# A change to a kernel

A Trainium2 kernel in raw Bass for eight cores. Each change is traced through the code before it is run; then its result is given, and at the end why.

## The inputs

From the reference program:

~~~python
kernel_name = 'mk_seq_postln_d1_jaxref_1024_4cdcf6'
def setup_inputs(seed: int = 0):
    np.random.seed(seed)
    _w = jnp.asarray
    def _L0_attn_setup():
        import jax, jax.numpy as jnp
        import numpy as np
        D_MODEL = 1024
        N_HEADS = 16
        def get_freqs(seq, n_dim):
            inv = 1.0 / 10000.0 ** (jnp.arange(0, n_dim, 2, dtype=jnp.float32) / n_dim)
            pos = jnp.arange(seq, dtype=jnp.float32)
            return pos[:, None] * inv[None, :]
        def rope(x, freq):
            xf = x.astype(jnp.float32)
            x1 = xf[..., 0::2]
            x2 = xf[..., 1::2]
            cos = jnp.cos(freq)[None, :, None, :]
            sin = jnp.sin(freq)[None, :, None, :]
            r1 = x1 * cos - x2 * sin
            r2 = x1 * sin + x2 * cos
            out = jnp.stack([r1, r2], axis=-1).reshape(x.shape)
            return out.astype(x.dtype)
        key = jax.random.key(seed)
        k1, k2, k3, k4, k5 = jax.random.split(key, 5)
        batch, seq = (2, 2048)
        x = jax.random.normal(k1, (batch, seq, D_MODEL), dtype=jnp.float16)
        scale = jnp.float16(0.02)
        qw = jax.random.normal(k2, (D_MODEL, D_MODEL), dtype=jnp.float16) * scale
        kw = jax.random.normal(k3, (D_MODEL, D_MODEL), dtype=jnp.float16) * scale
        vw = jax.random.normal(k4, (D_MODEL, D_MODEL), dtype=jnp.float16) * scale
        ow = jax.random.normal(k5, (D_MODEL, D_MODEL), dtype=jnp.float16) * scale
        return {'x': x, 'qw': qw, 'kw': kw, 'vw': vw, 'ow': ow}
    _L0_attn_in = _L0_attn_setup()
    def _L0_ffn_setup():
        import jax, jax.numpy as jnp
        import numpy as np
        H = 1024
        I = 4096
        E = 4
        LN_EPS = 1e-12
        def _layer_norm(x, gamma, beta, eps=LN_EPS):
            mu = jnp.mean(x, axis=-1, keepdims=True)
            var = jnp.mean(jnp.square(x - mu), axis=-1, keepdims=True)
            return (x - mu) * jax.lax.rsqrt(var + eps) * gamma + beta
        key = jax.random.key(seed)
        ks = jax.random.split(key, 8)
        B, S = (4, 512)
        scale = 0.02
        return {'hidden_states': jax.random.normal(ks[0], (B, S, H), jnp.float32), 'W_router': jax.random.normal(ks[1], (H, E), jnp.float32) * scale, 'W1': jax.random.normal(ks[2], (E, H, I), jnp.float32) * scale, 'b1': jax.random.normal(ks[3], (E, I), jnp.float32) * scale, 'Wo': jax.random.normal(ks[4], (I, H), jnp.float32) * scale, 'bo': jax.random.normal(ks[5], (H,), jnp.float32) * scale, 'ln_gamma': jnp.ones((H,), jnp.float32), 'ln_beta': jnp.zeros((H,), jnp.float32)}
    _L0_ffn_in = _L0_ffn_setup()
    _d = {
        "L0_attn_x": _L0_attn_in["x"],
        "L0_attn_qw": _L0_attn_in["qw"],
        "L0_attn_kw": _L0_attn_in["kw"],
        "L0_attn_vw": _L0_attn_in["vw"],
        "L0_attn_ow": _L0_attn_in["ow"],
        "L0_ffn_W_router": _L0_ffn_in["W_router"],
        "L0_ffn_W1": _L0_ffn_in["W1"],
        "L0_ffn_b1": _L0_ffn_in["b1"],
        "L0_ffn_Wo": _L0_ffn_in["Wo"],
        "L0_ffn_bo": _L0_ffn_in["bo"],
        "L0_ffn_ln_gamma": _L0_ffn_in["ln_gamma"],
        "L0_ffn_ln_beta": _L0_ffn_in["ln_beta"],
    }
    _x0 = _d["L0_attn_x"]
    _d["L0_attn_x"] = jax.random.normal(jax.random.fold_in(jax.random.key(seed), 1), (16, 2048, 1024), dtype=_x0.dtype)
    del _x0
    return _d
~~~

## The kernel

This version passes the check below. Parts that the changes do not touch are left out, as marked.

~~~python
import numpy as np
import concourse.bass as bass
import concourse.mybir as mybir
from concourse.bass_utils import run_bass_kernel_spmd
F32 = mybir.dt.float32
F16 = mybir.dt.float16
I32 = mybir.dt.int32
U8 = mybir.dt.uint8
AF = mybir.ActivationFunctionType
ALU = mybir.AluOpType
AX = mybir.AxisListType
D = 1024
S = 2048
NSEQ = 2
T = NSEQ * S
NT = T // 128
NH = 16
NCH = 8
TG = 512
NTG = S // TG
NP = NH // 2
NGR = NTG * NP
NE = 4
DFF = 4096
NIC = DFF // 128
SCALE = 1.0 / 32.0
MASKVAL = -60000.0
LN_EPS_OUT = 1e-5
LN_EPS_IN = 1e-12
NBIG = 16
NSMALL = 3
NB = NBIG + NSMALL
NST = 2 * NBIG + NSMALL
SLOTS = 128 * NST
CAP = 212832
FREE0 = 3072
# ... lines 37 to 39 left out
    def __init__(self, nc, base, lo, hi):
        self.nc, self.base, self.at, self.hi = nc, base, lo, hi
    def alloc(self, name, shape, dtype):
        per_part = int(np.prod(shape[1:])) * mybir.dt.size(dtype)
        h = self.nc.alloc_sbuf_tensor_at(name, list(shape), dtype, offset=self.base + self.at)
        self.at += (per_part + 31) // 32 * 32
        assert self.at <= self.hi, (name, self.at, self.hi)
        return h
def build():
    nc = bass.Bass("TRN2", target_bir_lowering=False)
    xT_d = nc.dram_tensor("xT", [D, T], F16, kind="ExternalInput").ap()
    xrows_d = nc.dram_tensor("xrows", [T, D], F16, kind="ExternalInput").ap()
    qw_d = nc.dram_tensor("qwq", [4, 128, NCH * 256], F16, kind="ExternalInput").ap()
    kw_d = nc.dram_tensor("kwq", [4, 128, NCH * 256], F16, kind="ExternalInput").ap()
    vw_d = nc.dram_tensor("vwh", [2, 128, NCH * 512], F16, kind="ExternalInput").ap()
    ow_d = nc.dram_tensor("oww", [D, D], F16, kind="ExternalInput").ap()
    wrb_d = nc.dram_tensor("wrb", [128, NE * D], F32, kind="ExternalInput").ap()
    w1_d = nc.dram_tensor("w1r", [NIC, 4, 128, 1024], F32, kind="ExternalInput").ap()
    b1_d = nc.dram_tensor("b1c", [128, 128], F32, kind="ExternalInput").ap()
    wo_d = nc.dram_tensor("wor", [NIC, 128, D], F32, kind="ExternalInput").ap()
    bo_d = nc.dram_tensor("bor", [128, D], F32, kind="ExternalInput").ap()
    gam_d = nc.dram_tensor("gamt", [128, D], F32, kind="ExternalInput").ap()
    bet_d = nc.dram_tensor("bett", [128, D], F32, kind="ExternalInput").ap()
    out_d = nc.dram_tensor("out", [T + SLOTS, D], F32, kind="ExternalOutput").ap()
    x1f_d = nc.dram_tensor("x1f", [T, D], F32, kind="Internal").ap()
    sums_d = nc.dram_tensor("sums", [2, 1024], F32, kind="Internal").ap()
    rec_d = nc.dram_tensor("recs", [2, 1024], F32, kind="Internal").ap()
    gd_d = nc.dram_tensor("gd", [NST, 128, NIC, 2, 128], F16, kind="Internal").ap()
# ... lines 68 to 70 left out
    cc_d = nc.inline_tensor(np.tile(np.cos(freq), (4, 1)).astype(np.float32), "cc_c")
    ss_d = nc.inline_tensor(np.tile(np.sin(freq), (4, 1)).astype(np.float32), "ss_c")
# ... lines 73 to 92 left out
    backing = nc.alloc_sbuf_tensor("backing", [128, CAP], U8)
    base = nc.lookup_mloc(backing).addr
    RP = Region(nc, base, 0, FREE0)
    attc_s = RP.alloc("attc", [128, 640], F16)
    id16_s, id64_s, mskt_s, mskq_s, ones_s = (attc_s[:, 128 * i:128 * i + 128] for i in range(5))
    id32_s = RP.alloc("id32", [128, 128], F32)
# ... lines 99 to 101 left out
    idg_s = RP.alloc("idg", [128, NST], I32)
    ids_s = RP.alloc("ids", [128, NST], I32)
# ... lines 104 to 108 left out
    RA = Region(nc, base, FREE0, E0)
    qT_s = [RA.alloc(f"qT{p}", [128, S], F16) for p in range(NP)]
    kT_s = [RA.alloc(f"kT{p}", [128, S], F16) for p in range(NP)]
    vp_s = RA.alloc("vp", [128, 12 * 1040], F16)
    vf_s = RA.alloc("vf", [128, 4 * 1040], F32)
    RX = Region(nc, base, E0, E1)
    xts_s = [RX.alloc("xts0", [128, NCH * TG], F16)]
    wqk_s = [[RX.alloc(f"w{n}0", [128, NCH * 256], F16) for n in "qk"]]
    wv_s = RX.alloc("wv", [128, NCH * 512], F16)
    rt1_s = RX.alloc("rt1", [128, 2 * TG], F32)
    rt2_s = RX.alloc("rt2", [128, 2 * TG], F32)
    vst_s = [RX.alloc(f"vst{i}", [128, 512], F16) for i in range(2)]
    RX = Region(nc, base, E1, CAP)
# ... lines 122 to 126 left out
    RE = Region(nc, base, E0, E1)
    e32_s = [RE.alloc(f"e32_{i}", [128, 1024], F32) for i in range(3)]
    ef_s = [RE.alloc(f"ef_{i}", [128, 1024], F32) for i in range(2)]
    ehi_s = [RE.alloc(f"ehi_{i}", [128, 1024], F16) for i in range(3)]
    elo_s = [RE.alloc(f"elo_{i}", [128, 1024], F16) for i in range(3)]
    crow_s = [RE.alloc(f"crow{i}", [65, TG], F16) for i in range(3)]
    RE = Region(nc, base, E1, CAP)
    raw_s = [RE.alloc(f"raw{i}", [65, 1024], F32) for i in range(3)]
    bc_s = RE.alloc("bc", [64, 1024], F32)
# ... lines 136 to 142 left out
    RF = Region(nc, base, FREE0, CAP)
# ... lines 144 to 151 left out
    X1 = RF.at
# ... lines 153 to 155 left out
    rows_s = [RF.alloc(f"rows{i}", [128, D], F32) for i in range(2)]
    G0 = RF.at
    gf_s = [RF.alloc(f"gf{i}", [128, 256], F32) for i in range(3)]
    gst_s = [RF.alloc(f"gst{i}", [128, 512], F16) for i in range(3)]
    b1b_s = RF.alloc("b1b", [128, NB * NIC], F32)
    RR = Region(nc, base, XL0, X1)
    wrb_s = RR.alloc("wrbs", [128, NE * D], F32)
    junk_s = [RR.alloc(f"junk{e}", [128, D], F32) for e in range(NE)]
    b1_s = RR.alloc("b1", [128, 128], F32)
    kc_s = RR.alloc("kc", [128, kc_np.shape[1]], F32)
    tri_s = RR.alloc("tri", [128, 256], F16)
    lg_s = RR.alloc("lg", [128, NT * NE], F32)
    ge_s = RR.alloc("ge", [128, NT * NE], F32)
    mx_s = RR.alloc("mx", [128, NT], F32)
    oh_s = RR.alloc("oh", [128, NT * NE], F32)
# ... lines 171 to 184 left out
    rh_s = RR.alloc("rh", [128, NT * 2 * NST], F16)
    idf_s = RR.alloc("idf", [128, 4 * NST], F32)
    b1w_s = RR.alloc("b1w", [128, NB * NIC], F32)
    RX = Region(nc, base, X0, XL0)
    xr_s = [RX.alloc(f"xr{i}", [128, D], F32) for i in range(4)]
    RW = Region(nc, base, X0, X1)
    woh_s = RW.alloc("woh", [128, NIC * D], F16)
    wol_s = RW.alloc("wol", [128, NIC * D], F16)
    y_s = [RW.alloc(f"y{i}", [128, D], F32) for i in range(2)]
# ... lines 194 to 196 left out
    gam_s, bet_s = [nc.alloc_sbuf_tensor_at(n, [128, D], F32,
                                            offset=base + X1 + 32768 + i * 4096)
                    for i, n in enumerate(("gams", "bets"))]
    bo_s = nc.alloc_sbuf_tensor_at("bos", [128, D], F32, offset=base + G0)
    PA = nc.alloc_psum_tensor("PA", [128, 2048], F32)
    PB = nc.alloc_psum_tensor("PB", [128, 1024], F32)
    PC = nc.alloc_psum_tensor("PC", [128, 1024], F32)
    def sem(name):
        return nc.alloc_semaphore(name=f"sem_{name}")
# ... lines 206 to 212 left out
    d_su, d_sl, d_rs, d_bc = sem("d_su"), sem("d_sl"), sem("d_rs"), sem("d_bc")
    d_x1st = [sem(f"d_x1st{i}") for i in range(2)]
    d_rc = sem("d_rc")
    d_xr = [sem(f"d_xr{i}") for i in range(4)]
    d_rows = [sem(f"d_rows{i}") for i in range(2)]
    d_slab = [sem(f"d_slab{i}") for i in range(2)]
    d_gst = [sem(f"d_gst{i}") for i in range(3)]
    d_gt = [[sem(f"d_gt{i}_{q}") for q in range(4)] for i in range(2)]
# ... lines 221 to 233 left out
    lg_v, oh_v, rank_t, bin_v, rh_v, id_t, id_v = (
        sem("lg_v"), sem("oh_v"), sem("rank_t"), sem("bin_v"), sem("rh_v"), sem("id_t"),
        sem("id_v"))
    tr_t, trh_s, trl_v = sem("tr_t"), sem("trh_s"), sem("trl_v")
# ... lines 238 to 240 left out
    xb_p, rb_p = sem("xb_p"), sem("rb_p")
# ... lines 242 to 245 left out
    def group(s, g):
        return s * NGR + g
    def n_units(g):
        return 4 * (g // NP) + 4
    def unit0(s, g):
        qg, p = g // NP, g % NP
        return s * 320 + NP * 2 * qg * (qg + 1) + p * n_units(g)
    def unit_cols(g, kt):
        return max(0, kt - 4 * (g // NP)) * 128
    def split(n):
        return n % 4 != 3
    def splits(n):
        return n + 1 - (n + 1) // 4
    def split_unit(a):
        return a // 3 * 4 + a % 3
    def v_tile(kt):
        k, v = (splits(kt) - 1, vp_s) if split(kt) else (kt // 4, vf_s)
        return v[:, k * 1040:(k + 1) * 1040]
    def both(t):
        return t[:, :].rearrange("p (h c) -> p h c", h=2)
    def chunk(g, i):
        return i - 4 if g % NP == 2 and g > NP and 4 <= i < 8 else None
    TASKS = [(g, k) for g in range(NGR) for k in range(n_units(g))]
    WHEN, LAST_AT = {}, {}
# ... lines 270 to 282 left out
    def ready(g, i, after):
        return [a for a, m in LAST_AT.items() if m == unit0(0, g) + i - after]
    def next_unit(g, i):
        return (g, i + 1) if i + 1 < n_units(g) else (g + 1, 0)
    def units():
        return [(g, i) for g in range(NGR) for i in range(n_units(g))]
    LAG = 3
    def kc(name):
        o, n = KO[name]
        return kc_s[:, o:o + n]
    def bin_tiles(b):
        return [2 * b, 2 * b + 1] if b < NBIG else [NBIG + b]
    def bin_cols(b):
        return (256 * b, 256) if b < NBIG else (256 * NBIG + 128 * (b - NBIG), 128)
    NG = NIC * NB
    def sync_prog(E):
        for dst, srcp in ((attc_s, att_d.ap()), (id32_s, id32_d.ap())):
            E.dma_start(out=dst[:], in_=srcp).then_inc(d_const, 16)
        def xts_load(s, tg):
            c = s * S + tg * TG
            E.dma_start(out=xts_s[tg][:].rearrange("p (d t) -> p d t", d=NCH),
                        in_=xT_d[:, c:c + TG].rearrange("(d p) t -> p d t", p=128)
                        ).then_inc(d_xts[tg], 16)
        def angles(tg):
            for dst, srcp in ((ccs_s, cc_d.ap()), (sss_s, ss_d.ap())):
                E.dma_start(out=dst[:, tg * TG:(tg + 1) * TG],
                            in_=srcp[:, tg * TG:(tg + 1) * TG]).then_inc(d_cs[tg], 16)
        def wqk_load(s, qd):
            if 4 * s + qd >= 2:
                E.wait_ge(proj_t, 32 * s + 8 * (qd - 1))
            for w, src in enumerate((qw_d, kw_d)):
                E.dma_start(out=wqk_s[qd % 2][w][:], in_=src[qd]).then_inc(d_wqk[qd % 2], 16)
        def first_loads(s):
            if s:
                E.wait_ge(pv_t, 320 * s)
            wqk_load(s, 0)
            xts_load(s, 0)
            E.dma_start(out=wv_s[:], in_=vw_d[0]).then_inc(d_wv, 16)
        def x1_out(s, k):
            for t in range(s * 16 + 4 * k, s * 16 + 4 * k + 4):
                E.wait_ge(x1_v, t + 1)
                E.dma_start(out=x1f_d[t * 128:(t + 1) * 128, :],
                            in_=z_s[t % 2][:]).then_inc(d_x1st[t % 2], 16)
        def rotated_out(s, qd, w):
            n = (s * 4 + qd) * 2 + w
            E.wait_ge(rope_v, 4 * (n + 1))
            for j in range(2):
                dst = (qT_s, kT_s)[w][2 * qd + j]
                for hh in range(2):
                    for eo in range(2):
                        r = 64 * j + 32 * hh
                        E.dma_start(out=dst[64 * hh + 32 * eo:64 * hh + 32 * eo + 32, :],
                                    in_=ro_s[w][r:r + 32, eo * S:(eo + 1) * S]
                                    ).then_inc(d_ro[w], 16)
        def sums_out(s, g):
            G = group(s, g)
            E.wait_ge(raw_k, G + 1)
            E.dma_start(out=sums_d[G % 2:G % 2 + 1, :], in_=raw_s[G % 3][64:65, :]).then_inc(d_su, 16)
            E.wait_ge(d_su, 16 * (G + 1))
            if G >= 2:
                E.wait_ge(rc_v, G - 1)
            E.dma_start(out=sm_in[G % 2][:],
                        in_=sums_d[G % 2:G % 2 + 1, :].rearrange("a (p c) -> (a p) c", c=8)
                        ).then_inc(d_sl, 16)
        def recips_back(s, g):
            G = group(s, g)
            E.wait_ge(rc_v, G + 1)
            E.dma_start(out=rec_d[G % 2:G % 2 + 1, :].rearrange("a (p c) -> (a p) c", c=8),
                        in_=sm_rc[G % 2][:]).then_inc(d_rs, 16)
            E.wait_ge(d_rs, 16 * (G + 1))
            if G:
                E.wait_ge(mul_p, G)
            E.dma_start(out=bc_s[:], in_=rec_d[G % 2:G % 2 + 1, :].broadcast_to([64, 1024])
                        ).then_inc(d_bc, 16)
        def residual_rows(s, k, half):
            for tt in (2 * half, 2 * half + 1):
                t = s * 16 + 4 * k + tt
                if t >= 2:
                    E.wait_ge(z_v, t - 1)
                E.dma_start(out=xrow_s[t % 2][:], in_=xrows_d[t * 128:(t + 1) * 128, :]
                            ).then_inc(d_xrow[t % 2], 16)
        for s in range(NSEQ):
            if s == 0:
                first_loads(0)
            else:
# ... lines 368 to 372 left out
                    xts_load(s, tg)
                angles(tg)
            wqk_load(s, 1)
            for qd in range(4):
                if qd in (1, 2):
                    rotated_out(s, qd - 1, 0)
                    rotated_out(s, qd - 1, 1)
                    wqk_load(s, qd + 1)
                if qd == 2:
                    E.wait_ge(vproj_t, 32 * s + 16)
                    E.dma_start(out=wv_s[:], in_=vw_d[1]).then_inc(d_wv, 16)
            for qd in (2, 3):
                rotated_out(s, qd, 0)
                rotated_out(s, qd, 1)
            E.wait_ge(vproj_t, 32 * (s + 1))
# ... lines 388 to 410 left out
        def w1_load(k):
            if k >= 2:
                E.wait_ge(sll_v, 2 * (k - 1))
            E.dma_start(out=stage_s[k % 2][:], in_=w1_d[k // 4, k % 4]).then_inc(d_slab[k % 2], 16)
        w1_load(0)
        w1_load(1)
        for t in range(NT):
            if t >= 4:
                E.wait_ge(lg_v, t - 3)
            E.dma_start(out=xr_s[t % 4][:],
                        in_=x1f_d[t * 128:(t + 1) * 128, :]).then_inc(d_xr[t % 4], 16)
        for k in range(2, NIC * 4):
            w1_load(k)
        def g_joint(q):
            last = (8 * q + 7) * NB + 1
            for i in range(3):
                E.wait_ge(d_gst[i], 16 * ((last - i) // 3 + 1))
            if q < 2:
                E.wait_ge(ff_t, NG if q else (NIC - 1) * NB)
            else:
                E.wait_ge(joint_t, q - 1)
            for st in range(4):
                E.dma_start(out=gt_s[q % 2][:, st * 2048:(st + 1) * 2048],
                            in_=gd_d[st, :, 8 * q:8 * q + 8].rearrange("p a h c -> p (a h c)")
                            ).then_inc(d_gt[q % 2][st], 16)
        def g_load(st):
# ... lines 437 to 442 left out
            else:
                E.wait_ge(y_t, max(4, st - 1))
            for q in range(4):
                E.dma_start(out=gt_s[st % 2][:, q * 2048:(q + 1) * 2048],
# ... lines 447 to 459 left out
        for st in range(4, NST):
            g_load(st)
    def pool_prog(E):
        def lows(s, g, kt):
            n = unit0(s, g) + kt
            if split(n):
                a = splits(n) - 1
                c0 = unit_cols(g, kt)
                E.wait_ge(exp_s, n + 1)
                E.wait_ge(hi_s, a + 1)
                if a >= 3:
                    E.wait_ge(pv_t, split_unit(a - 3) + 1)
                E.tensor_tensor(both(elo_s[a % 3])[:, :, c0:512], both(e32_s[a % 3])[:, :, c0:512],
                                both(ehi_s[a % 3])[:, :, c0:512], ALU.subtract).then_inc(lo_p, 1)
        def normalize(s, g, step):
            G, p = group(s, g), g % NP
            raw = raw_s[G % 3]
            if step == 0:
                E.wait_ge(d_bc, 16 * (G + 1))
                if G:
                    E.wait_ge(atl_p, G)
                E.tensor_tensor(t32_s[0:64, :], raw[0:64, 0:512], bc_s[:, 0:512], ALU.mult)
            elif step == 1:
                E.drain()
                E.tensor_tensor(t32_s[64:128, :], raw[0:64, 512:1024], bc_s[:, 512:1024],
                                ALU.mult).then_inc(mul_p, 1)
                E.wait_ge(mul_p, G + 1)
            elif step == 2:
                if g >= NP:
                    E.wait_ge(ow_t, s * 16 + 4 * (g // NP))
                E.tensor_copy(athi_s[p][:], t32_s[:]).then_inc(ath_p, 1)
            else:
                E.wait_ge(ath_p, G + 1)
                E.tensor_tensor(atlo_s[p][:], t32_s[:], athi_s[p][:],
                                ALU.subtract).then_inc(atl_p, 1)
        for s in range(NSEQ):
            E.wait_ge(vproj_t, 32 * (s + 1))
# ... lines 497 to 505 left out
                            normalize(s, a, step)
        def row_gather(st):
            E.indirect_dma_start(
                rows_s[st % 2][:], None, x1f_d[:, :],
                IndirectOffsetOnAxis(idg_s[:, st:st + 1], 0)).then_inc(d_rows[st % 2], 16)
        def bin_gather(b):
            for st in bin_tiles(b):
                if st >= 2:
                    E.wait_ge(tr_t, st - 1)
                row_gather(st)
        def g_store(ic, b):
            G = ic * NB + b
            t0, n = bin_tiles(b)[0], len(bin_tiles(b))
            E.wait_ge(gl_v, G + 1)
            E.dma_start(out=gd_d[t0:t0 + n, :, ic].rearrange("t p h c -> p t (h c)"),
                        in_=gst_s[G % 3][:, 0:256 * n].rearrange("p (t x) -> p t x", t=n)
                        ).then_inc(d_gst[G % 3], 16)
        E.wait_ge(id_v, 1)
        for i in range(2):
            E.wait_ge(d_x1st[i], 16 * 8 * NSEQ)
        bin_gather(0)
        bin_gather(1)
        for ic in range(NIC):
            for b in range(NB):
                if ic == 0 and b + 2 < NB:
                    bin_gather(b + 2)
                g_store(ic, b)
        for i in range(3):
            E.wait_ge(d_gst[i], 16 * ((NG - 1 - i) // 3 + 1))
        E.dma_start(out=bo_s[:], in_=bo_d).then_inc(d_bo, 16)
        E.wait_ge(ff_t, NG)
        E.wait_ge(d_tail, 32)
        E.wait_ge(d_bo, 16)
        def out_scatter(st):
            E.wait_ge(out_v, st + 1)
            E.indirect_dma_start(
                out_d[:, :], IndirectOffsetOnAxis(ids_s[:, st:st + 1], 0),
                y_s[st % 2][:], None).then_inc(d_out[st % 2], 16)
        for st in range(NST):
            if st >= 2:
                E.wait_ge(ty_v, st - 1)
            else:
                E.wait_ge(trl_v, NST)
            row_gather(st)
            E.wait_ge(d_rows[st % 2], 16 * ((NST - st % 2 + 1) // 2 + st // 2 + 1))
            if st >= 2:
                E.wait_ge(d_out[st % 2], 16 * (st // 2))
            E.tensor_tensor(y_s[st % 2][:], rows_s[st % 2][:], bo_s[:], ALU.add).then_inc(xb_p, 1)
            E.wait_ge(xb_p, st + 1)
            E.tensor_tensor(rows_s[st % 2][:], rows_s[st % 2][:], bet_s[:],
                            ALU.add).then_inc(rb_p, 1)
            if st:
                out_scatter(st - 1)
        out_scatter(NST - 1)
        for i in range(2):
            E.wait_ge(d_out[i], 16 * ((NST - i + 1) // 2))
    def tensor_prog(E):
        E.wait_ge(d_const, 16 * 2)
        def qk_task(s, qd, w, tg):
            u = s * 32 + qd * 8 + w * 4 + tg
            ps = PA[:, (u % 2) * 1024:(u % 2) * 1024 + 1024]
            if w == 0 and tg == 0:
                E.wait_ge(d_wqk[qd % 2], 32 * (2 * s + qd // 2 + 1))
            if qd == 0 and w == 0:
                E.wait_ge(d_xts[tg], 16 * (s + 1))
            if u >= 2:
                E.wait_ge(rope_rd, u - 1)
# ... lines 573 to 610 left out
        def shift_rows(s, g):
            G = group(s, g)
            E.wait_ge(negc_v, G + 1)
            if G:
                E.wait_ge(crow_k, 2 * G)
            for h in range(2):
                for j in range(4):
                    mm = E.matmul(PB[96:97, 512 * h + 128 * j:512 * h + 128 * j + 128],
                                  negc_s[:, 4 * h + j:4 * h + j + 1], id16_s,
                                  start=True, stop=True)
            mm.then_inc(crow_t, 1)
# ... lines 622 to 668 left out
        def values_back(s, g, i):
            while i < LAG and g > 0:
                g, i = g - 1, i + n_units(g - 1)
            if i >= LAG:
                values(s, g, i - LAG)
        def output_part(tt, ps, pairs):
            for c in pairs:
                for lo in range(2):
                    at = (atlo_s if lo else athi_s)[c][:, tt * 128:(tt + 1) * 128]
                    for jg in range(2):
                        mm = E.matmul(ps[:, jg * 512:(jg + 1) * 512], at,
                                      ow_s[:, c * D + jg * 512:c * D + (jg + 1) * 512],
                                      start=(c == 0 and lo == 0), stop=(c == NP - 1 and lo == 1))
            return mm
        def output_chunk(s, k, tt):
            t = s * 16 + 4 * k + tt
            if tt == 0:
                E.wait_ge(atl_p, group(s, NP * k) + NP)
                E.wait_ge(d_ow, 16 * (s + 1))
                E.wait_ge(mx_v, max(unit0(s, a) + b + 1 for a, b in WHEN[NP * k + 10, 3]))
            else:
                E.wait_ge(z_v, t)
            output_part(tt, PC, range(NP)).then_inc(ow_t, 1)
# ... lines 692 to 746 left out
        for t in range(NT):
            mm = E.matmul(PB[:, 0:2 * NST], ohl_s[:, t * 128:(t + 1) * 128],
                          rh_s[:, t * 2 * NST:(t + 1) * 2 * NST],
                          start=(t == 0), stop=(t == NT - 1))
        mm.then_inc(id_t, 1)
        E.wait_ge(id_v, 1)
        def bin_transposes(b):
            for st in bin_tiles(b):
                PX = (PB, PC)[st % 2]
                E.wait_ge(d_rows[st % 2], 16 * (st // 2 + 1))
                if st >= 2:
                    E.wait_ge(trl_v, st - 1)
                for c in range(NCH):
                    mm = E.transpose(PX[:, c * 128:(c + 1) * 128],
                                     rows_s[st % 2][:, c * 128:(c + 1) * 128], id32_s[:])
                mm.then_inc(tr_t, 1)
        held = []
        for b in range(NB):
            r = E.alloc_register(name=f"bin{b}")
            E.reg_load(r, bexp_s[0:1, b:b + 1])
            held.append(r)
        bin_transposes(0)
        for ic in range(NIC):
            ip = ic % 2
            E.wait_ge(slh_s, (ic + 1) * NCH)
            E.wait_ge(sll_v, (ic + 1) * NCH)
            for b in range(NB):
                G = ic * NB + b
# ... lines 775 to 803 left out
        def second(ps, g, ic):
            gh, gl = g[:, 0:128], g[:, 128:256]
            for j in (0, 512):
                E.matmul(ps[:, j:j + 512], gh, woh_s[:, ic * D + j:ic * D + j + 512],
                         start=(ic == 0), stop=False)
            for j in (0, 512):
                E.matmul(ps[:, j:j + 512], gh, wol_s[:, ic * D + j:ic * D + j + 512],
                         start=False, stop=False)
            for j in (0, 512):
                mm = E.matmul(ps[:, j:j + 512], gl, woh_s[:, ic * D + j:ic * D + j + 512],
                              start=False, stop=(ic == NIC - 1))
            return mm
        for ic in range(NIC):
# ... lines 817 to 827 left out
        for st in range(4, NST):
# ... lines 829 to 834 left out
    def scalar_prog(E):
# ... lines 836 to 858 left out
        def result_out(s, g):
            G = group(s, g)
            E.wait_ge(pv_t, unit0(s, g) + n_units(g))
            if G >= 3:
                E.wait_ge(mul_p, G - 2)
            E.activation(raw_s[G % 3][:], PB[0:65, :], AF.Copy).then_inc(raw_k, 1)
        def shift_out(s, g):
            G = group(s, g)
            E.wait_ge(crow_t, G + 1)
            for h in range(2):
                E.activation(crow_s[G % 3][64 * h:64 * h + 1, :],
                             PB[96:97, 512 * h:512 * h + 512], AF.Copy).then_inc(crow_k, 1)
        def layer_norm(s, k, tt):
            t = s * 16 + k * 4 + tt
            E.wait_ge(z_v, t + 1)
            E.activation(sq16a_s[:], z_s[t % 2][:], AF.Square, accum_out=vec_s[:, 10:11])
            E.mul(vec_s[:, 1:2], vec_s[:, 8:9], 1.0 / D)
            E.drain()
            E.square(vec_s[:, 2:3], vec_s[:, 1:2]).then_inc(ms_s, 1)
            E.wait_ge(var_v, t + 1)
            E.activation(vec_s[:, 4:5], vec_s[:, 3:4], AF.Sqrt, bias=eps5_s[:]).then_inc(rt_s, 1)
# ... lines 880 to 913 left out
        def w1_high(ic):
            if ic >= 2:
                E.wait_ge(ff_t, (ic - 1) * NB)
            for dc in range(NCH):
                k = ic * 4 + dc // 2
                E.wait_ge(d_slab[k % 2], 16 * (k // 2 + 1))
                E.activation(w1t_s[ic % 2][2 * dc][:],
                             stage_s[k % 2][:, dc % 2 * 512:dc % 2 * 512 + 512],
                             AF.Copy).then_inc(slh_s, 1)
        def high_rows(b):
            for st in bin_tiles(b):
                PX = (PB, PC)[st % 2]
                E.wait_ge(tr_t, st + 1)
                E.activation(xh_all[:, :, st * 128:(st + 1) * 128],
                             PX[:, :].rearrange("p (d c) -> p d c", c=128),
                             AF.Copy).then_inc(trh_s, 1)
        E.wait_ge(d_rc, 64)
        w1_high(0)
        E.wait_ge(lg_v, NT)
        high_rows(0)
        for ic in range(NIC):
            if ic + 1 < NIC and ic:
                w1_high(ic + 1)
            for b in range(NB):
                if ic == 0 and b + 1 < NB:
                    high_rows(b + 1)
                G = ic * NB + b
# ... lines 941 to 945 left out
                if G == 0:
                    E.wait_ge(bin_v, 1)
                E.activation(gf_s[G % 3][:, 0:n], PA[:, (G % 4) * 512:(G % 4) * 512 + n], AF.Gelu,
                             bias=b1b_s[:, b * NIC + ic:b * NIC + ic + 1]).then_inc(gel_s, 1)
# ... lines 950 to 960 left out
        for st in range(NST):
# ... lines 962 to 978 left out
    def route(E):
        def te(t):
            return t[:].rearrange("p (t e) -> p t e", e=NE)
        def per_e(ap):
            return ap.unsqueeze(1).broadcast_to([128, NT, NE])
        small = [sm_s[:, 4 * i:4 * i + 4] for i in range(40)]
        (n4, f4, r4, key, rank, top, fcum, fst, bpos, c4, q4, qcum, qst, u4, d4, f256, a256,
         delta) = small[:18]
        one = sm_s[:, 200:208]
        E.wait_ge(d_rc, 64)
        for t in range(NT):
            E.wait_ge(d_xr[t % 4], 16 * (t // 4 + 1))
            for e in range(NE):
                r = E.scalar_tensor_tensor(junk_s[e][:], xr_s[t % 4][:], 1.0,
                                           wrb_s[:, e * D:(e + 1) * D], ALU.mult, ALU.mult,
                                           accum_out=lg_s[:, t * NE + e:t * NE + e + 1])
            r.then_inc(lg_v, 1)
            E.drain()
        E.tensor_reduce(mx_s[:], te(lg_s), AX.X, ALU.max)
# ... lines 998 to 1091 left out
        E.tensor_tensor(rh4[:, :, 0, :], eq3,
                        kc("tile").unsqueeze(2).broadcast_to([128, NT, NST]), ALU.mult)
        E.tensor_scalar(rh4[:, :, 1, :], eq3, kc("p1"), None, ALU.mult).then_inc(rh_v, 1)
        be = be_s[:].rearrange("p (b e) -> p b e", e=NE)
        bw = bw_s[:].rearrange("p (b e) -> p b e", e=NE)
        def edges(lo, hi, first, last, got, wrk):
            n = hi - lo
            num = kc("bins")[:, lo:hi].unsqueeze(2).broadcast_to([128, n, NE])
            E.tensor_tensor(got[:, lo:hi], num, first.unsqueeze(1).broadcast_to([128, n, NE]),
                            ALU.is_ge)
            E.tensor_tensor(wrk[:, lo:hi], num, last.unsqueeze(1).broadcast_to([128, n, NE]),
                            ALU.is_lt)
            E.drain()
            E.tensor_tensor(got[:, lo:hi], got[:, lo:hi], wrk[:, lo:hi], ALU.mult)
            E.drain()
# ... lines 1107 to 1123 left out
        for e in range(NE):
# ... lines 1125 to 1128 left out
            if e:
                E.tensor_tensor(b1b_s[:], b1b_s[:], b1w_s[:], ALU.add)
                E.drain()
        E.drain().then_inc(bin_v, 1)
        v, w, a = idf_s[:, 0:NST], idf_s[:, NST:2 * NST], idf_s[:, 2 * NST:3 * NST]
        E.wait_ge(id_t, 1)
        E.tensor_copy(a, PB[:, NST:2 * NST])
        E.drain()
        E.scalar_tensor_tensor(v, PB[:, 0:NST], 128.0, a, ALU.mult, ALU.add)
        E.drain()
        E.scalar_tensor_tensor(w, v, 0.0, kc("past"), ALU.is_equal, ALU.mult)
        E.tensor_scalar(a, v, 1.0, 0.0, ALU.subtract, ALU.max)
        E.drain()
        E.scalar_tensor_tensor(v, v, -1.0, w, ALU.add, ALU.add)
        E.tensor_copy(idg_s[:], a)
        E.drain()
        E.tensor_copy(ids_s[:], v)
        E.drain().then_inc(id_v, 1)
    def vector_prog(E):
        E.memset(eps5_s[:], LN_EPS_OUT)
        E.memset(eps12_s[:], LN_EPS_IN).then_inc(k_eps, 1)
        E.wait_ge(d_const, 16 * 2)
        def rotate(s, qd, w, tg):
            u = s * 32 + qd * 8 + w * 4 + tg
            ps = both(PA[:, (u % 2) * 1024:(u % 2) * 1024 + 1024])
            cols = slice(tg * TG, (tg + 1) * TG)
            if qd == 0 and w == 0:
                E.wait_ge(d_cs[tg], 32 * (s + 1))
            E.wait_ge(proj_t, u + 1)
            E.tensor_tensor(both(rt1_s), ps, ccs_s[:, cols].unsqueeze(1).broadcast_to([128, 2, TG]),
                            ALU.mult)
            E.tensor_tensor(both(rt2_s), ps, sss_s[:, cols].unsqueeze(1).broadcast_to([128, 2, TG]),
                            ALU.mult).then_inc(rope_rd, 1)
            E.drain()
            n = (s * 4 + qd) * 2 + w
            if tg == 0 and s * 4 + qd:
                E.wait_ge(d_ro[w], 16 * 8 * (s * 4 + qd))
            E.tensor_tensor(ro_s[w][:, cols], rt1_s[:, 0:TG], rt2_s[:, TG:2 * TG], ALU.subtract)
            E.tensor_tensor(ro_s[w][:, S + tg * TG:S + (tg + 1) * TG], rt1_s[:, TG:2 * TG],
                            rt2_s[:, 0:TG], ALU.add).then_inc(rope_v, 1)
            E.drain()
        def max_part(s, g, k):
            qg = g // NP
            j, ch = k // (qg + 1), k % (qg + 1)
            w = 512 if ch < qg else 128 * (j + 1)
            n = unit0(s, g) + k
            E.wait_ge(mx_t, n + 1)
            E.tensor_reduce(mxc_s[g % 2][:].rearrange("p (h j c) -> p h j c", h=2, j=4)[:, :, j, ch],
                            both(PC)[:, :, 0:w], AX.X, ALU.max).then_inc(mx_v, 1)
        def max_all(s, g):
            G = group(s, g)
            E.drain()
            if G:
                E.wait_ge(crow_t, G)
            E.tensor_reduce(negc_s[:].rearrange("p (h j) -> p h j", h=2),
                            mxc_s[g % 2][:].rearrange("p (h j c) -> p h j c", h=2, j=4)[:, :, :, 0:g // NP + 1],
                            AX.X, ALU.max, negate=True).then_inc(negc_v, 1)
            E.drain()
        def reciprocals(s, g):
            G = group(s, g)
            E.wait_ge(d_sl, 16 * (G + 1))
            if G >= 2:
                E.wait_ge(d_rs, 16 * (G - 1))
            E.reciprocal(sm_rc[G % 2][:], sm_in[G % 2][:]).then_inc(rc_v, 1)
        def residual(s, k, tt, ps):
            t = s * 16 + k * 4 + tt
            z = z_s[t % 2]
            E.wait_ge(ow_t, t + 1)
            E.wait_ge(d_xrow[t % 2], 16 * (t // 2 + 1))
            if t >= 2:
                E.wait_ge(d_x1st[t % 2], 16 * (t // 2))
            E.scalar_tensor_tensor(z[:], ps, 1.0, xrow_s[t % 2][:], ALU.mult, ALU.add,
                                   accum_out=vec_s[:, 8:9]).then_inc(z_v, 1)
        def norm(s, k, tt):
            t = s * 16 + k * 4 + tt
            z = z_s[t % 2]
            E.wait_ge(ms_s, t + 1)
            E.scalar_tensor_tensor(vec_s[:, 3:4], vec_s[:, 10:11], 1.0 / D, vec_s[:, 2:3],
                                   ALU.mult, ALU.subtract).then_inc(var_v, 1)
            E.drain()
            E.wait_ge(rt_s, t + 1)
            E.reciprocal(vec_s[:, 5:6], vec_s[:, 4:5])
            E.drain()
            E.tensor_scalar(z[:], z[:], vec_s[:, 1:2], vec_s[:, 5:6], ALU.subtract,
                            ALU.mult).then_inc(x1_v, 1)
        for s in range(NSEQ):
            for qd in range(4):
                for w in range(2):
                    for tg in range(NTG):
                        rotate(s, qd, w, tg)
            E.wait_ge(vev_s, 32 * (s + 1))
            E.wait_ge(vf_k, 8 * (s + 1))
            E.memset(vp_s[:, :].rearrange("p (t c) -> p t c", c=1040)[:, :, 64::65], 1.0)
            E.memset(vf_s[:, :].rearrange("p (t c) -> p t c", c=1040)[:, :, 64::65],
# ... lines 1223 to 1248 left out
        def w1_low(ic):
            if ic >= 2:
                E.wait_ge(ff_t, (ic - 1) * NB)
            for dc in range(NCH):
                E.wait_ge(slh_s, ic * NCH + dc + 1)
                E.tensor_tensor(w1t_s[ic % 2][2 * dc + 1][:],
                                stage_s[(ic * 4 + dc // 2) % 2][:, dc % 2 * 512:dc % 2 * 512 + 512],
                                w1t_s[ic % 2][2 * dc][:], ALU.subtract).then_inc(sll_v, 1)
        def low_rows(b):
            for st in bin_tiles(b):
                PX = (PB, PC)[st % 2]
                E.wait_ge(trh_s, st + 1)
                E.tensor_tensor(xl_all[:, :, st * 128:(st + 1) * 128],
                                PX[:, :].rearrange("p (d c) -> p d c", c=128),
                                xh_all[:, :, st * 128:(st + 1) * 128],
                                ALU.subtract).then_inc(trl_v, 1)
        w1_low(0)
        low_rows(0)
        for ic in range(NIC):
            if ic + 1 < NIC and ic:
                w1_low(ic + 1)
            for b in range(NB):
                if ic == 0 and b + 1 < NB:
                    low_rows(b + 1)
                G = ic * NB + b
# ... lines 1274 to 1276 left out
                E.tensor_tensor(g2[:, :, 1],
                                gf_s[G % 3][:, 0:n].rearrange("p (t c) -> p t c", c=128),
                                g2[:, :, 0], ALU.subtract).then_inc(gl_v, 1)
                if ic == 0 and b == 3:
                    w1_low(1)
        E.wait_ge(ff_t, NG)
        for k in range(NIC):
            E.wait_ge(woh_k, k + 1)
            E.tensor_tensor(wol_s[:, k * D:(k + 1) * D], stage_s[k % 2][:],
                            woh_s[:, k * D:(k + 1) * D], ALU.subtract).then_inc(wol_k, 1)
        E.wait_ge(d_tail, 32)
        bank = (PA[:, 0:1024], PA[:, 1024:2048], PB[:, :], PC[:, :])
        for st in range(NST):
            y, r = y_s[st % 2], rows_s[st % 2]
            E.wait_ge(y_t, st + 1)
            E.wait_ge(xb_p, st + 1)
            E.scalar_tensor_tensor(y[:], bank[st % 4], 1.0, y[:], ALU.mult, ALU.add,
                                   accum_out=vec_s[:, 12:13]).then_inc(tz_v, 1)
            E.wait_ge(tms_s, st + 1)
            E.scalar_tensor_tensor(vec_s[:, 3:4], vec_s[:, 13:14], 1.0 / D, vec_s[:, 2:3],
                                   ALU.mult, ALU.subtract).then_inc(tvar_v, 1)
            E.scalar_tensor_tensor(y[:], y[:], vec_s[:, 1:2], gam_s[:], ALU.subtract, ALU.mult)
            E.drain()
# ... lines 1300 to 1303 left out
            E.scalar_tensor_tensor(y[:], y[:], vec_s[:, 5:6], r[:], ALU.mult, ALU.add,
                                   accum_out=vec_s[:, 14:15]).then_inc(ty_v, 1)
            E.wait_ge(oms_s, st + 1)
            E.scalar_tensor_tensor(vec_s[:, 3:4], vec_s[:, 15:16], 1.0 / D, vec_s[:, 2:3],
                                   ALU.mult, ALU.subtract).then_inc(ovar_v, 1)
            E.drain()
            E.wait_ge(ort_s, st + 1)
# ... lines 1311 to 1316 left out
        def _(eng):
            sync_prog(eng)
        @block.gpsimd
        def _(eng):
            pool_prog(eng)
        @block.tensor
        def _(eng):
            tensor_prog(eng)
        @block.scalar
        def _(eng):
            scalar_prog(eng)
        @block.vector
        def _(eng):
            vector_prog(eng)
# ... lines 1331 to 1345 left out
    for qd in range(4):
# ... lines 1347 to 1352 left out
    def by_columns(w, n):
        return np.ascontiguousarray(
            w.reshape(NCH, 128, D // n, n).transpose(2, 1, 0, 3).reshape(D // n, 128, NCH * n))
# ... lines 1356 to 1380 left out
def kernel(**inputs):
    in_maps = _stage_inputs(inputs)
    nc = build()
    res = run_bass_kernel_spmd(nc, in_maps, core_ids=list(range(8)))
    out = np.concatenate([np.asarray(r["out"])[:T] for r in res.results], axis=0)
    return out.reshape(16, 2048, 1024).astype(np.float32)
~~~

## The check

Each version is built for the chip and then run in the instruction-level simulator with its race detector on. The run must end, and the outputs must be finite and agree with the reference within bounds. A version can fail by a data race, a semaphore race, a deadlock, NaN or inf, wrong values, a read of memory that it has not written, or a refusal by the build. The simulator fills memory that was never written with NaN and refuses most reads of bytes that still belong to an earlier tile.

## Change 1, to the kernel above

~~~diff
--- before.py
+++ after.py
@@ -109,9 +109,14 @@
     RA = Region(nc, base, FREE0, E0)
     qT_s = [RA.alloc(f"qT{p}", [128, S], F16) for p in range(NP)]
     kT_s = [RA.alloc(f"kT{p}", [128, S], F16) for p in range(NP)]
+    wrl_s, lj_s, lx_s = ([nc.alloc_sbuf_tensor_at(f"{n}{i}", [128, w * D], F32,
+                                                  offset=base + FREE0 + 4096 * o)
+                          for i, o in enumerate(at)]
+                         for n, w, at in (("wrl", 2, (6, 14)), ("lj", 1, (12, 13)), ("lx", 1, (4, 5))))
     vp_s = RA.alloc("vp", [128, 12 * 1040], F16)
     vf_s = RA.alloc("vf", [128, 4 * 1040], F32)
     RX = Region(nc, base, E0, E1)
+    RW0 = RX
     xts_s = [RX.alloc("xts0", [128, NCH * TG], F16)]
     wqk_s = [[RX.alloc(f"w{n}0", [128, NCH * 256], F16) for n in "qk"]]
     wv_s = RX.alloc("wv", [128, NCH * 512], F16)
@@ -129,7 +134,11 @@
     ef_s = [RE.alloc(f"ef_{i}", [128, 1024], F32) for i in range(2)]
     ehi_s = [RE.alloc(f"ehi_{i}", [128, 1024], F16) for i in range(3)]
     elo_s = [RE.alloc(f"elo_{i}", [128, 1024], F16) for i in range(3)]
-    crow_s = [RE.alloc(f"crow{i}", [65, TG], F16) for i in range(3)]
+    crow_s = [RE.alloc(f"crow{i}", [65, TG], F16) for i in range(2)]
+    RE.at = max(RE.at, RW0.at)
+    lg_s = RE.alloc("lg", [128, NT * NE], F32)
+    LG0 = RE.at - 4 * NT * NE
+    crow_s += [RE.alloc("crow2", [65, TG], F16)]
     RE = Region(nc, base, E1, CAP)
     raw_s = [RE.alloc(f"raw{i}", [65, 1024], F32) for i in range(3)]
     bc_s = RE.alloc("bc", [64, 1024], F32)
@@ -158,13 +167,13 @@
     gf_s = [RF.alloc(f"gf{i}", [128, 256], F32) for i in range(3)]
     gst_s = [RF.alloc(f"gst{i}", [128, 512], F16) for i in range(3)]
     b1b_s = RF.alloc("b1b", [128, NB * NIC], F32)
+    rows_s += [RF.alloc(f"rows{i}", [128, D], F32) for i in range(2, 4)]
     RR = Region(nc, base, XL0, X1)
     wrb_s = RR.alloc("wrbs", [128, NE * D], F32)
     junk_s = [RR.alloc(f"junk{e}", [128, D], F32) for e in range(NE)]
     b1_s = RR.alloc("b1", [128, 128], F32)
     kc_s = RR.alloc("kc", [128, kc_np.shape[1]], F32)
     tri_s = RR.alloc("tri", [128, 256], F16)
-    lg_s = RR.alloc("lg", [128, NT * NE], F32)
     ge_s = RR.alloc("ge", [128, NT * NE], F32)
     mx_s = RR.alloc("mx", [128, NT], F32)
     oh_s = RR.alloc("oh", [128, NT * NE], F32)
@@ -185,6 +194,7 @@
     rh_s = RR.alloc("rh", [128, NT * 2 * NST], F16)
     idf_s = RR.alloc("idf", [128, 4 * NST], F32)
     b1w_s = RR.alloc("b1w", [128, NB * NIC], F32)
+    assert RR.at <= LG0 and LG0 + NT * NE * 4 <= X1
     RX = Region(nc, base, X0, XL0)
     xr_s = [RX.alloc(f"xr{i}", [128, D], F32) for i in range(4)]
     RW = Region(nc, base, X0, X1)
@@ -213,8 +223,10 @@
     d_su, d_sl, d_rs, d_bc = sem("d_su"), sem("d_sl"), sem("d_rs"), sem("d_bc")
     d_x1st = [sem(f"d_x1st{i}") for i in range(2)]
     d_rc = sem("d_rc")
+    d_wl = sem("d_wl")
+    d_lx = [sem(f"d_lx{i}") for i in range(2)]
     d_xr = [sem(f"d_xr{i}") for i in range(4)]
-    d_rows = [sem(f"d_rows{i}") for i in range(2)]
+    d_rows = [sem(f"d_rows{i}") for i in range(4)]
     d_slab = [sem(f"d_slab{i}") for i in range(2)]
     d_gst = [sem(f"d_gst{i}") for i in range(3)]
     d_gt = [[sem(f"d_gt{i}_{q}") for q in range(4)] for i in range(2)]
@@ -287,6 +299,8 @@
     def units():
         return [(g, i) for g in range(NGR) for i in range(n_units(g))]
     LAG = 3
+    EARLY = 12
+    REST = range(EARLY, NT)
     def kc(name):
         o, n = KO[name]
         return kc_s[:, o:o + n]
@@ -361,6 +375,11 @@
                     E.wait_ge(z_v, t - 1)
                 E.dma_start(out=xrow_s[t % 2][:], in_=xrows_d[t * 128:(t + 1) * 128, :]
                             ).then_inc(d_xrow[t % 2], 16)
+        def logit_rows(t):
+            if t >= 2:
+                E.wait_ge(lg_v, t - 1)
+            E.dma_start(out=lx_s[t % 2][:], in_=x1f_d[t * 128:(t + 1) * 128, :]
+                        ).then_inc(d_lx[t % 2], 16)
         for s in range(NSEQ):
             if s == 0:
                 first_loads(0)
@@ -373,6 +392,11 @@
                     xts_load(s, tg)
                 angles(tg)
             wqk_load(s, 1)
+            if s:
+                for h in range(2):
+                    E.dma_start(out=wrl_s[h][:], in_=wrb_d[:, h * 2 * D:h * 2 * D + 2 * D]).then_inc(d_wl, 16)
+                for t in range(2):
+                    logit_rows(t)
             for qd in range(4):
                 if qd in (1, 2):
                     rotated_out(s, qd - 1, 0)
@@ -381,6 +405,11 @@
                 if qd == 2:
                     E.wait_ge(vproj_t, 32 * s + 16)
                     E.dma_start(out=wv_s[:], in_=vw_d[1]).then_inc(d_wv, 16)
+                if s and qd < 3:
+                    for t in range(4 * qd + 2, min(4 * qd + 6, EARLY)):
+                        logit_rows(t)
+            if s:
+                E.wait_ge(lg_v, EARLY)
             for qd in (2, 3):
                 rotated_out(s, qd, 0)
                 rotated_out(s, qd, 1)
@@ -414,8 +443,8 @@
             E.dma_start(out=stage_s[k % 2][:], in_=w1_d[k // 4, k % 4]).then_inc(d_slab[k % 2], 16)
         w1_load(0)
         w1_load(1)
-        for t in range(NT):
-            if t >= 4:
+        for t in REST:
+            if t >= EARLY + 4:
                 E.wait_ge(lg_v, t - 3)
             E.dma_start(out=xr_s[t % 4][:],
                         in_=x1f_d[t * 128:(t + 1) * 128, :]).then_inc(d_xr[t % 4], 16)
@@ -506,12 +535,12 @@
                             normalize(s, a, step)
         def row_gather(st):
             E.indirect_dma_start(
-                rows_s[st % 2][:], None, x1f_d[:, :],
-                IndirectOffsetOnAxis(idg_s[:, st:st + 1], 0)).then_inc(d_rows[st % 2], 16)
+                rows_s[st % 4][:], None, x1f_d[:, :],
+                IndirectOffsetOnAxis(idg_s[:, st:st + 1], 0)).then_inc(d_rows[st % 4], 16)
         def bin_gather(b):
             for st in bin_tiles(b):
-                if st >= 2:
-                    E.wait_ge(tr_t, st - 1)
+                if st >= 4:
+                    E.wait_ge(tr_t, st - 3)
                 row_gather(st)
         def g_store(ic, b):
             G = ic * NB + b
@@ -523,12 +552,12 @@
         E.wait_ge(id_v, 1)
         for i in range(2):
             E.wait_ge(d_x1st[i], 16 * 8 * NSEQ)
-        bin_gather(0)
-        bin_gather(1)
+        for b in range(3):
+            bin_gather(b)
         for ic in range(NIC):
             for b in range(NB):
-                if ic == 0 and b + 2 < NB:
-                    bin_gather(b + 2)
+                if ic == 0 and b + 3 < NB:
+                    bin_gather(b + 3)
                 g_store(ic, b)
         for i in range(3):
             E.wait_ge(d_gst[i], 16 * ((NG - 1 - i) // 3 + 1))
@@ -547,12 +576,12 @@
             else:
                 E.wait_ge(trl_v, NST)
             row_gather(st)
-            E.wait_ge(d_rows[st % 2], 16 * ((NST - st % 2 + 1) // 2 + st // 2 + 1))
+            E.wait_ge(d_rows[st % 4], 16 * ((NST - st % 4 + 3) // 4 + st // 4 + 1))
             if st >= 2:
                 E.wait_ge(d_out[st % 2], 16 * (st // 2))
-            E.tensor_tensor(y_s[st % 2][:], rows_s[st % 2][:], bo_s[:], ALU.add).then_inc(xb_p, 1)
+            E.tensor_tensor(y_s[st % 2][:], rows_s[st % 4][:], bo_s[:], ALU.add).then_inc(xb_p, 1)
             E.wait_ge(xb_p, st + 1)
-            E.tensor_tensor(rows_s[st % 2][:], rows_s[st % 2][:], bet_s[:],
+            E.tensor_tensor(rows_s[st % 4][:], rows_s[st % 4][:], bet_s[:],
                             ALU.add).then_inc(rb_p, 1)
             if st:
                 out_scatter(st - 1)
@@ -753,12 +782,12 @@
         def bin_transposes(b):
             for st in bin_tiles(b):
                 PX = (PB, PC)[st % 2]
-                E.wait_ge(d_rows[st % 2], 16 * (st // 2 + 1))
+                E.wait_ge(d_rows[st % 4], 16 * (st // 4 + 1))
                 if st >= 2:
                     E.wait_ge(trl_v, st - 1)
                 for c in range(NCH):
                     mm = E.transpose(PX[:, c * 128:(c + 1) * 128],
-                                     rows_s[st % 2][:, c * 128:(c + 1) * 128], id32_s[:])
+                                     rows_s[st % 4][:, c * 128:(c + 1) * 128], id32_s[:])
                 mm.then_inc(tr_t, 1)
         held = []
         for b in range(NB):
@@ -986,8 +1015,8 @@
          delta) = small[:18]
         one = sm_s[:, 200:208]
         E.wait_ge(d_rc, 64)
-        for t in range(NT):
-            E.wait_ge(d_xr[t % 4], 16 * (t // 4 + 1))
+        for t in REST:
+            E.wait_ge(d_xr[t % 4], 16 * ((t - EARLY) // 4 + 1))
             for e in range(NE):
                 r = E.scalar_tensor_tensor(junk_s[e][:], xr_s[t % 4][:], 1.0,
                                            wrb_s[:, e * D:(e + 1) * D], ALU.mult, ALU.mult,
@@ -1092,6 +1121,20 @@
         E.tensor_tensor(rh4[:, :, 0, :], eq3,
                         kc("tile").unsqueeze(2).broadcast_to([128, NT, NST]), ALU.mult)
         E.tensor_scalar(rh4[:, :, 1, :], eq3, kc("p1"), None, ALU.mult).then_inc(rh_v, 1)
+        v, w, a = idf_s[:, 0:NST], idf_s[:, NST:2 * NST], idf_s[:, 2 * NST:3 * NST]
+        E.wait_ge(id_t, 1)
+        E.tensor_copy(a, PB[:, NST:2 * NST])
+        E.drain()
+        E.scalar_tensor_tensor(v, PB[:, 0:NST], 128.0, a, ALU.mult, ALU.add)
+        E.drain()
+        E.scalar_tensor_tensor(w, v, 0.0, kc("past"), ALU.is_equal, ALU.mult)
+        E.tensor_scalar(a, v, 1.0, 0.0, ALU.subtract, ALU.max)
+        E.drain()
+        E.scalar_tensor_tensor(v, v, -1.0, w, ALU.add, ALU.add)
+        E.tensor_copy(idg_s[:], a)
+        E.drain()
+        E.tensor_copy(ids_s[:], v)
+        E.drain().then_inc(id_v, 1)
         be = be_s[:].rearrange("p (b e) -> p b e", e=NE)
         bw = bw_s[:].rearrange("p (b e) -> p b e", e=NE)
         def edges(lo, hi, first, last, got, wrk):
@@ -1130,20 +1173,6 @@
                 E.tensor_tensor(b1b_s[:], b1b_s[:], b1w_s[:], ALU.add)
                 E.drain()
         E.drain().then_inc(bin_v, 1)
-        v, w, a = idf_s[:, 0:NST], idf_s[:, NST:2 * NST], idf_s[:, 2 * NST:3 * NST]
-        E.wait_ge(id_t, 1)
-        E.tensor_copy(a, PB[:, NST:2 * NST])
-        E.drain()
-        E.scalar_tensor_tensor(v, PB[:, 0:NST], 128.0, a, ALU.mult, ALU.add)
-        E.drain()
-        E.scalar_tensor_tensor(w, v, 0.0, kc("past"), ALU.is_equal, ALU.mult)
-        E.tensor_scalar(a, v, 1.0, 0.0, ALU.subtract, ALU.max)
-        E.drain()
-        E.scalar_tensor_tensor(v, v, -1.0, w, ALU.add, ALU.add)
-        E.tensor_copy(idg_s[:], a)
-        E.drain()
-        E.tensor_copy(ids_s[:], v)
-        E.drain().then_inc(id_v, 1)
     def vector_prog(E):
         E.memset(eps5_s[:], LN_EPS_OUT)
         E.memset(eps12_s[:], LN_EPS_IN).then_inc(k_eps, 1)
@@ -1211,11 +1240,28 @@
             E.drain()
             E.tensor_scalar(z[:], z[:], vec_s[:, 1:2], vec_s[:, 5:6], ALU.subtract,
                             ALU.mult).then_inc(x1_v, 1)
+        def logit(t, e):
+            if t == 0 and e == 0:
+                E.wait_ge(d_wl, 32)
+            if e == 0:
+                E.wait_ge(d_lx[t % 2], 16 * (t // 2 + 1))
+            r = E.scalar_tensor_tensor(lj_s[e % 2][:], lx_s[t % 2][:], 1.0,
+                                       wrl_s[e // 2][:, e % 2 * D:e % 2 * D + D],
+                                       ALU.mult, ALU.mult,
+                                       accum_out=lg_s[:, t * NE + e:t * NE + e + 1])
+            if e == NE - 1:
+                r.then_inc(lg_v, 1)
+            if e % 2:
+                E.drain()
         for s in range(NSEQ):
             for qd in range(4):
                 for w in range(2):
                     for tg in range(NTG):
                         rotate(s, qd, w, tg)
+                        u = qd * 8 + w * 4 + tg
+                        if s and u < 2 * EARLY:
+                            for e in (0, 1):
+                                logit(u // 2, u % 2 * 2 + e)
             E.wait_ge(vev_s, 32 * (s + 1))
             E.wait_ge(vf_k, 8 * (s + 1))
             E.memset(vp_s[:, :].rearrange("p (t c) -> p t c", c=1040)[:, :, 64::65], 1.0)
@@ -1287,7 +1333,7 @@
         E.wait_ge(d_tail, 32)
         bank = (PA[:, 0:1024], PA[:, 1024:2048], PB[:, :], PC[:, :])
         for st in range(NST):
-            y, r = y_s[st % 2], rows_s[st % 2]
+            y, r = y_s[st % 2], rows_s[st % 4]
             E.wait_ge(y_t, st + 1)
             E.wait_ge(xb_p, st + 1)
             E.scalar_tensor_tensor(y[:], bank[st % 4], 1.0, y[:], ALU.mult, ALU.add,
~~~

### Trace

**Step 1. The diff in order.**
- wrl, lj and lx alias the qT and kT slots by fixed offset.
- crow is split, and lg moves between crow1 and crow2.
- rows grows to four buffers, with four d_rows semaphores.
- An assert on LG0 is added.
- Semaphores d_wl and d_lx are added, with EARLY = 12 and REST = 12..31.
- Sync gains logit_rows, the wrl loads and a wait `lg_v, EARLY`. The xr loop starts at 12.
- Pool gathers use st % 4 and run three bins ahead. The tail counts change.
- The tensor engine waits on d_rows[st % 4].
- Route starts at t = 12. The block ending in id_v moves ahead of the bin tables and bin_v.
- Vector gains logit inside the rotate loop. The tail reads rows_s[st % 4].

**Step 2. Do the aliases hit live heads?** Each qT or kT is 2048 × 2 = 4096 bytes. Offsets 4 and 5 are qT4/qT5 (lx), 6–7 are qT6/qT7 (wrl0), 12 and 13 are kT4/kT5 (lj), and 14–15 are kT6/kT7 (wrl1). In sequence 1, `rotated_out` for qd 0 and 1 writes offsets 0–3 and 8–11, which are disjoint. Quads 2 and 3 write offsets 4–7 and 12–15, but only after `E.wait_ge(lg_v, EARLY)`, and the twelfth lg_v follows the last logit. The old readers, sequence 0's scores, precede `E.wait_ge(pv_t, 320 * s)` in first_loads(1). The call itself is among left-out lines.

**Step 3. Can the new waits lock?** Sync loads t = 0, 1, then 2..5 (qd 0), 6..9 (qd 1) and 10, 11 (qd 2). Vector runs logit t at u = 2t and 2t + 1.
- First: t = 2 waits lg_v 1, which logit 0 gives after u = 1.
- Middle: t = 9 waits lg_v 8, given at u = 15. Those rotations use qd 1 weights already loaded.
- Last: t = 11 waits lg_v 10, given at u = 19. Logit 10 is needed after rotate 20, and its load sits behind `vproj_t, 32 * s + 16`.

With rope_rd at 21, the projections can reach u = 22, so sixteen V tasks must come before that. The interleave with v_task is left out, so no lock is shown.

**Step 4. Are x1f rows 0..11 in DRAM when logit_rows reads them?** No d_x1st wait is printed in logit_rows. `residual` for t = 12 and 13 waits d_x1st at 16 × 6, which covers stores 0..11, and `x1_out(0, 3)` makes sync wait on x1_v 13 and beyond. Where that call stands relative to logit_rows is left out, so the ordering is plausible but not settled.

**Step 5. Logit instructions themselves.** The operands are F32 SBUF tensors of 1024 columns each. lj[e % 2] is reused at e = 2 after the drain that follows e = 1. accum_out goes to distinct lg columns. `d_lx[t % 2], 16 * (t // 2 + 1)` counts one load per parity, and the next load of a parity waits until the earlier tile was consumed. Route later fills t = 12..31 with `(t - EARLY) // 4 + 1`. Since 12 % 4 = 0, the slot counts start at 1 correctly.

**Step 6. Space.** The printed RX sum is 8192 + 8192 + 8192 + 8192 + 2048 = 34816. RE with two crows is 12288 + 8192 + 6144 + 6144 + 2048 = 34816. Adding lg (512) and crow2 (1024) gives 36352, against 35840 before. E1 is defined in left-out lines, so this limit cannot be formed. Two more rows add 8192 bytes to RF, whose full total is also partly unseen.

**Step 7. Four-deep gathers.** A gather of st ≥ 4 waits tr_t st − 3, meaning st − 4 has been transposed. bin_gather(2) does st = 4 (tr_t 1) and st = 5 (tr_t 2). A middle one, st = 20, waits 17. The last, st = 34, waits 31. The tensor side waits 16 × (st // 4 + 1), one gather per slot in flight. The tail counts for 35 tiles are (35 − i + 3) // 4 = 9, 9, 9, 8 for i = 0..3, which are the true counts. This arithmetic holds.

**Step 8. What else did the old place of id_v order?** Before the change, vector finished be, bw and the b1b loop, incremented bin_v, and only then waited id_t and incremented id_v. Anyone past id_v was therefore also past the bin tables. After the change, vector runs `rh_v`, `E.wait_ge(id_t, 1)`, the id arithmetic and `E.drain().then_inc(id_v, 1)`. Only then do `be = ...` and the edges code produce the bin tables.

The consumers of id_v are two. Pool uses idg_s, written before the increment, so its first gathers are safe. ids_s is also written before it.

The tensor engine runs `mm.then_inc(id_t, 1)`, `E.wait_ge(id_v, 1)`, the definition of bin_transposes, then for b = 0..18 `E.reg_load(r, bexp_s[0:1, b:b + 1])`, all in contiguous printed lines. There is no wait on bin_v between them.

**Step 9. Who writes bexp_s, and when?** It is read per bin as the bin's expert, and the per-bin expert membership is built by `edges(...)` into be_s, which now follows id_v. The statement storing bexp_s is not printed. Neither the printed part of route before rh_v nor the moved id block writes it. The visible code between the edges helper and bin_v has a gap, lines 1107 to 1123, where such a store belongs.

Could an earlier tensor wait on bin_v, in left-out lines 692 to 746, protect it? That would come before the id matmul, whose id_t vector now needs before bin_v, so it would lock instead. The printed scalar wait, `if G == 0: E.wait_ge(bin_v, 1)`, guards only the GELU path and comes after the tensor engine must already have chosen weights.

So the reg_load and the vector write of bexp_s have no semaphore path. The Trainium skill's architecture page states that engines run independent instruction streams ordered only through semaphores. The 19 register loads start right after id_v, while vector still has several drained operations to run.

**Step 10. Remaining places.** b1b_s is guarded by bin_v on the scalar engine. PB is read by the moved block before id_v, and transposes into PB follow id_v. The tail reads r = rows_s[st % 4] after `xb_p`, with the remaining rb_p use partly left out. Nothing worse appears.

**Step 11. Weighing.** The lost order between the vector write of bexp_s and the tensor engine's reg_load is met on every schedule, since the only shared signal now precedes the write. The race detector should report it at or before any wrong expert choice affects values. Less certain are stale or never-written bytes being reported as such, the unseen E1 limit, and the unseen x1_out order. The forecast is a data race on bexp_s.

Verdict before the run: it fails with a data race (chance of passing: 8 in 100).

### Result

The version read memory that it had not written, or went out of bounds.

~~~text
RuntimeError: Attempt to read data for sbuf tensor bexp_50 (id: 14) accessed memory that's uninitialized
~~~

## Trying a fix

Steps 8 and 9 found this fault: `bexp_50` is the tensor that `E.reg_load(r, bexp_s[0:1, b:b + 1])` reads after `id_v`, now incremented before the bin tables. The register loads need `bin_v`; waiting there keeps the first Pool gathers early.

~~~diff
--- before.py
+++ after.py
@@ -791,4 +791,5 @@
                 mm.then_inc(tr_t, 1)
         held = []
+        E.wait_ge(bin_v, 1)
         for b in range(NB):
             r = E.alloc_register(name=f"bin{b}")
~~~

The increment of `bin_v` sits on the drain after the bin tables, so all 19 register loads follow the table writes, as do the transposes behind them. No lock arises: `id_t` and `id_v` come earlier, and the tables likely need nothing later from the tensor engine. The unseen order of the `x1f` reads and the reuse of the added row buffers could still hide a second fault, but the run likely passed the former already. Chance of passing: 88 in 100.

The patched version passed the check.

The run confirms that the wait on `bin_v` removes the unwritten read and brings no lock; the patched version was not run on a chip. It cures the fault with more order than needed: `bin_transposes(0)`, which does not read `bexp_s`, now also follows the bin tables, so their overlap is given up. The first Pool gathers, st 0 to 3, which wait for no `tr_t`, stay early. The forecast's remark on tables needing nothing later from the tensor engine guessed at left-out lines. The store into `bexp_s` is not printed either; that it lies between `id_v` and `bin_v` is inferred from the error and from the pass with this one wait added.

## Why change 1 failed

The deciding rule is the check's refusal of a read of memory that the version has not written; the missing order comes from the code. Before the change Vector raised `bin_v` before `id_v`, so the wait on `id_v` implied finished bin tables, the only protection printed. A chip could be harmed too: the Trainium skill's architecture page says that engines run in parallel, ordered only by semaphores, so the registers could hold stale bytes.

The trace in hindsight. Steps 8 and 9 found the lines and the lost order. Step 11 went wrong: "The race detector should report it at or before any wrong expert choice affects values", with never-written bytes ranked as less certain. It assumed that the race report comes first.

The printed order argued otherwise. The loads follow the wait on `id_v` at once, while Vector has the `edges` comparisons, several drains and the loop over `NE` still to go. Step 9 itself noted the delay and that neither the printed part of `route` before `rh_v` nor the moved block writes `bexp_s`. A register load from SBUF that comes before its tensor's first write meets the refusal of unwritten memory, so that verdict should have ranked above the data race.

The recounts in steps 3, 6 and 7 agree with the code: the trips of `logit_rows`, 36352 against 35840 bytes, and tail counts 9, 9, 9, 8. No second fault was established; the patched version leaves the open points of steps 4 and 6 as they were, and it passed.

To carry over. When a change moves a semaphore increment earlier in an engine's stream, list every waiter and check which other results it relied on from the work that used to precede the increment. If the reader is a register load from SBUF and now runs before its tensor's first write, expect the unwritten-read refusal rather than a race report.
